# A change to a kernel

A Trainium2 kernel in raw Bass for eight cores. Each change is traced through the code before it is run; then its result is given, and at the end why.

## The inputs

From the reference program:

~~~python
kernel_name = 'mk_recurrent_d1_jaxref_1024_8783a4'
~~~

The reference program's inputs, by name, type and shape, before any split over the cores:

~~~text
L0_attn_x: float32 [8, 4096, 1024]
L0_attn_decay_logit: float32 [1024]
L0_attn_W: float32 [1024, 1024]
L0_attn_b: float32 [1024]
L0_attn_conv_w: float32 [1024, 1, 5]
L0_attn_conv_b: float32 [1024]
L0_ffn_cn_w1: float32 [1024, 1024]
L0_ffn_cn_b1: float32 [1024]
L0_ffn_cn_w2: float32 [1024, 512]
L0_ffn_cn_b2: float32 [512]
L0_ffn_cn_w3: float32 [512, 256]
L0_ffn_cn_b3: float32 [256]
L0_ffn_cn_w4: float32 [256, 1]
L0_ffn_cn_b4: float32 [1]
L0_ffn_gc_w1: float32 [1024, 512]
L0_ffn_gc_b1: float32 [512]
L0_ffn_gc_w2: float32 [512, 256]
L0_ffn_gc_b2: float32 [256]
L0_ffn_gc_w3: float32 [256, 1]
L0_ffn_gc_b3: float32 [1]
L0_ffn_adaptive_range: float32 [1]
~~~

## The kernel

This version passes the check below. Parts that the changes do not touch are left out, as marked.

~~~python
import numpy as np
from contextlib import ExitStack
import concourse.bass as bass
import concourse.mybir as mybir
from concourse.bass_utils import run_bass_kernel_spmd
F32 = mybir.dt.float32
BF16 = mybir.dt.bfloat16
AF = mybir.ActivationFunctionType
ALU = mybir.AluOpType
AX = mybir.AxisListType
P = 128
D = 1024
NCH = D // P
T = 4096
TT = 256
NT = T // TT
# ... lines 17 to 29 left out
SV_GB2 = 42
# ... lines 31 to 33 left out
SV = 88
def build_nc():
    nc = bass.Bass("TRN2", target_bir_lowering=False)
    xt = nc.dram_tensor("x_t", [NT, P, NCH * TT], F32, kind="ExternalInput").ap()
# ... lines 38 to 44 left out
    sv_h = nc.dram_tensor("svec", [P, SV], F32, kind="ExternalInput").ap()
    sr_h = nc.dram_tensor("srow", [1, 4], F32, kind="ExternalInput").ap()
    yt = nc.dram_tensor("y_t", [NT, P, NCH * TT], F32, kind="ExternalOutput").ap()
    scr = nc.dram_tensor("scr_stats", [NB * 2 * P], F32, kind="Internal").ap()
    uses = [0] * 8
    slot = {}
    held = [None] * 8
    def place(key, bank):
        slot[key] = (bank, uses[bank], held[bank])
# ... lines 54 to 60 stand in the diff
        place(("u", 0, j), (2 * j) % 6)
        place(("v", 0, j), (2 * j + 1) % 6)
    place(("l2", 0, 0, 0), 2)
    place(("l2", 0, 0, 1), 3)
    place(("l3", 0, 0), 4)
    place(("l4", 0, 0), 5)
    for d in range(4):
        place(("a", 0, d), d)
# ... lines 69 to 72 left out
    for k in range(NT):
# ... lines 74 to 78 left out
        place(("l2", k, 1, 0), 2)
        place(("l2", k, 1, 1), 3)
# ... lines 81 to 86 left out
        if k + 1 < NT:
            place(("l2", k + 1, 0, 0), 0)
            place(("l2", k + 1, 0, 1), 2)
        place(("l2", k, 2, 0), 1)
        place(("l2", k, 2, 1), 3)
# ... lines 92 to 97 left out
    with ExitStack() as ctx:
        e_ = ctx.enter_context
        def sb(name, shape, dt):
            return e_(nc.sbuf_tensor(name, shape, dt))
# ... lines 102 to 106 left out
        w2b = sb("w2b", [P, NCH, 512], BF16)
# ... lines 108 to 112 left out
        svec = sb("svec_s", [P, SV], F32)
        srb = sb("srb", [P, 4], F32)
        a_t = sb("a_t", [P, NCH], F32)
        a_s = sb("a_s", [P, NCH], F32)
        oma = sb("oma", [P, NCH], F32)
        bsum = sb("bsum", [P, NCH], F32)
        half_b = sb("half_b", [P, 2], F32)
        c0col = sb("c0col", [P, 1], F32)
        c1col = sb("c1col", [P, 1], F32)
# ... lines 122 to 127 stand in the diff
        bnst = sb("bnst", [P, 4, 2, 6], F32)
        sd = sb("sd", [P, NB], F32)
        stat = sb("stat", [P, NT, 2, 2], F32)
        mrT = [sb(f"mrT{i}", [P, 32], F32) for i in range(2)]
        rm = sb("rm", [P, NB], F32)
        rmsum = sb("rmsum", [P, 1], F32)
        MR = sb("MR", [P, 512], F32)
        xn = [sb(f"xn{i}", [P, NCH * TT], F32) for i in range(3)]
        xnb = [sb(f"xnb{i}", [P, NCH, TT + 4], BF16) for i in range(2)]
        scanb = sb("scanb", [P, NCH, TT], F32)
# ... lines 138 to 140 left out
        h1 = [sb(f"h1_{i}", [P, NCH, TT], BF16) for i in range(2)]
# ... lines 142 to 146 left out
        al2 = sb("al2", [P, TT], F32)
        be2 = sb("be2", [P, TT], F32)
        al3, be3 = kt
        sv_ = [sb(f"sret{i}", [P, NCH * TT], F32) for i in range(2)]
        Zb = sb("Zb", [P, NCH * TT], F32)
        Ss = sb("Ss", [P, NCH * TT], F32)
        xsum = sb("xsum", [P, 4, TT], BF16)
        xr = [sb(f"xr{i}", [P, NCH * TT], F32) for i in range(2)]
# ... lines 155 to 161 stand in the diff
            return t[:].rearrange("p (c t) -> p c t", c=NCH)
        def bl(t):
            return t[:].rearrange("p (b f) -> p b f", b=2)
        def by_tile(t):
            return t[:].rearrange("p (t b) -> p t b", b=2)
        def shared(k):
            return pre[:].rearrange("p a b t -> p (a b) t") if k == 0 else ct(Ss)
        s_small = sem("s_small")
# ... lines 170 to 182 left out
        s_xl = sem("s_xl")
        s_out = [sem(f"s_out{i}") for i in range(2)]
# ... lines 185 to 200 left out
        s_gd = sem("s_gd")
# ... lines 202 to 204 left out
        s_cast = sem("s_cast")
        s_halo = sem("s_halo")
# ... lines 207 to 214 left out
        s_h1 = [sem(f"s_h1_{i}") for i in range(3)]
# ... lines 216 to 221 left out
        s_ev = sem("s_ev")
        s_zm = sem("s_zm")
        s_out3 = sem("s_out3")
        s_tg = sem("s_tg")
        s_f2 = sem("s_f2")
        s_fin = sem("s_fin")
        block = e_(nc.Block())
        def emptied(key):
            if key == "gz":
                return s_gd, 2
# ... lines 232 to 234 left out
            if kind == "z":
                return s_gd, 1
# ... lines 237 to 242 left out
            if kind == "l2":
# ... lines 244 to 248 left out
            return s_ev, 4 * k + key[2] + 1
        @block.sync
        def _(sync):
            sync.dma_start(out=svec[:], in_=sv_h).then_inc(s_small, 16)
            sync.dma_start(out=srb[:], in_=sr_h.broadcast_to([P, 4])).then_inc(s_small, 16)
            def ring_load(i):
                if i >= 5:
                    sync.wait_ge(s_z, i - 4)
                sync.dma_start(out=ring[i % 5][:], in_=xr_h[i]).then_inc(s_rl[i % 5], 16)
            def x_load(k):
                sync.dma_start(out=xn[k % 3][:], in_=xt[k]).then_inc(s_x[k % 3], 16)
            def w_load(i):
                if i >= 2:
                    sync.wait_ge(s_wc, i - 1)
                sync.dma_start(out=sv_[i % 2][:], in_=wts_h[i]).then_inc(s_wst[i % 2], 16)
# ... lines 264 to 269 left out
            def mean_spread(k):
                sync.wait_ge(s_mr, 16 * (k - 1))
                sync.dma_start(out=ct(xn[k % 3]), in_=MR[:, 0:TT].unsqueeze(1).broadcast_to([P, NCH, TT])
# ... lines 273 to 285 left out
            ring_load(10)
            ring_load(11)
            w_load(3)
            for i in range(12, NT):
                ring_load(i)
            for h in range(2):
                sync.wait_ge(s_mrT, h + 1)
                dst = scr[h * 4096:(h + 1) * 4096].rearrange("(j i q) -> i j q", i=4, q=32)
# ... lines 294 to 300 stand in the diff
                    else:
                        sync.wait_ge(s_out3, k)
                    mean_spread(k + 2)
                if k + 3 < NT:
# ... lines 305 to 319 stand in the diff
            pool.memset(ident, 1.0).then_inc(s_id, 1)
            pool.wait_ge(s_id, 1)
            pool.affine_select(out=ident, in_=ident, pattern=[[1, P]], compare_op=ALU.is_equal, fill=0.0,
                               base=0, channel_multiplier=-1).then_inc(s_id, 1)
            pool.wait_ge(s_small, 32)
            for i in range(40):
                d = pool.affine_select(
                    out=diag[:, i, :],
                    in_=svec[:, SV_CW + i:SV_CW + i + 1].broadcast_to([P, P]),
# ... lines 329 to 331 left out
            def halo(k):
                if k + 1 < NT:
                    pool.wait_ge(s_xn, k + 2)
                    pool.tensor_copy(out=xnb[k % 2][:, :, TT + 2:TT + 4], in_=ct(xn[(k + 1) % 3])[:, :, 0:2])
                    if k >= 1:
                        pool.wait_ge(s_ev, 4 * k)
                    pool.tensor_copy(out=xnb[(k + 1) % 2][:, :, 0:2],
                                     in_=ct(xn[k % 3])[:, :, TT - 2:TT]).then_inc(s_halo, 1)
                else:
                    pool.wait_ge(s_ev, 4 * (k - 1))
                    pool.memset(xnb[k % 2][:, :, TT + 2:TT + 4], 0.0).then_inc(s_halo, 1)
            def add_x(k):
                pool.wait_ge(s_nm[k % 3], 16 * ((k - 2) // 3 + 1))
                pool.dma_start(out=xn[k % 3][:], in_=xt[k], accum_op=ALU.add).then_inc(s_xc[k % 3], 16)
            def add_residual(k):
                pool.wait_ge(s_fin, k + 1)
                pool.dma_start(out=xr[k % 2][:], in_=xt[k], accum_op=ALU.add).then_inc(s_xa[k % 2], 16)
            pool.memset(xnb[0][:, :, 0:2], 0.0)
            pool.wait_ge(s_r, 2)
            pool.dma_start(out=w2b[:], in_=w2_h).then_inc(s_w2, 16)
# ... lines 352 to 365 left out
        def _(act):
            act.wait_ge(s_small, 32)
            act.activation(out=a_t[:], in_=svec[:, SV_DL:SV_DL + 8], func=AF.Tanh, scale=0.5).then_inc(s_at, 1)
            def filled(key):
                b, before, _ = slot[key]
                act.wait_ge(s_full[b], before + 1)
                return pb[b]
            def root(g):
                a, b = 2 * GROUPS[g][0], 2 * GROUPS[g][-1] + 2
                act.wait_ge(s_ve, g + 1)
                act.activation(out=sd[:, a:b], in_=sd[:, a:b], func=AF.Sqrt).then_inc(s_sq, 1)
            def cast_x(k):
                act.wait_ge(s_xn, k + 1)
                act.activation(out=xnb[k % 2][:, :, 2:TT + 2], in_=ct(xn[k % 3]), func=AF.Copy).then_inc(s_cast, 1)
            def cast_scan(k):
                act.wait_ge(s_scan, k + 1)
                act.activation(out=svb[:], in_=scanb[:], func=AF.Copy).then_inc(s_sv, 1)
            def gelu_u(k, j):
                bank = filled(("u", k, j))
                for m in (0, 1):
                    act.activation(out=h1[1][:, 2 * j + m, :], in_=bank[:, m * TT:(m + 1) * TT], func=AF.Gelu,
                                   bias=svec[:, SV_B1 + 2 * j + m:SV_B1 + 2 * j + m + 1]).then_inc(s_h1[0], 1)
            def snap(k, j):
                act.wait_ge(s_sh, 4 * k + j + 1)
                if k >= 2:
                    act.wait_ge(s_uv, 4 * (k - 1) + j + 1)
                bank = pb[slot[("u", k, j)][0]]
                act.activation(out=shared(k)[:, 2 * j:2 * j + 2, :], in_=bank[:].rearrange("p (c t) -> p c t", c=2),
                               func=AF.Copy).then_inc(s_snap, 1)
            def keep_u(k, j):
                bank = filled(("u", k, j))
                if k >= 1:
                    act.wait_ge(s_pm, 8 * (k - 1) + 4 + j + 1)
                act.activation(out=Us[:, 2 * j:2 * j + 2, :], in_=bank[:].rearrange("p (c t) -> p c t", c=2),
                               func=AF.Copy).then_inc(s_ku, 1)
            def gelu_pre(k, c, j):
                n = 8 * k + 4 * (c - 1) + j
                act.wait_ge(s_pre, n + 1)
                for m in (0, 1):
                    act.activation(out=h1[0][:, 2 * j + m, :], in_=pre[:, n % 4, m, :], func=AF.Gelu,
                                   bias=svec[:, SV_B1 + 2 * j + m:SV_B1 + 2 * j + m + 1]).then_inc(s_h1[c], 1)
            def gelu2(k, c, d):
                bank = filled(("l2", k, c, d))
                for m in (0, 1):
                    e = 2 * d + m
                    act.activation(out=h2[c == 0][:, e, :], in_=bank[:, m * TT:(m + 1) * TT], func=AF.Gelu,
                                   bias=svec[:, SV_B2 + e:SV_B2 + e + 1]).then_inc(s_h2[c], 1)
            def gelu3(k, c):
                bank = filled(("l3", k, c))
                for m in (0, 1):
                    act.activation(out=h3[c == 0][:, m, :], in_=bank[:, m * TT:(m + 1) * TT], func=AF.Gelu,
                                   bias=svec[:, SV_B3 + m:SV_B3 + m + 1]).then_inc(s_h3[c], 1)
            def tanh_k(k, c):
                bank = filled(("l4", k, c))
                act.activation(out=tk[c][:], in_=bank[:, 0:TT], func=AF.Tanh, scale=0.5,
                               bias=half_b[:, 0:1]).then_inc(s_tk[c], 1)
            def evict(k, d):
                bank = filled(("a", k, d))
                if d == 0 and k >= 2:
                    act.wait_ge(s_fin, k - 1)
                for m in (0, 1):
                    e = 2 * d + m
                    a = act.activation(out=ct(sv_[k % 2])[:, e, :], in_=bank[:, m * TT:(m + 1) * TT],
                                       func=AF.Identity, bias=bsum[:, e:e + 1])
                a.then_inc(s_ev, 1)
            def tanh_out(k):
                act.wait_ge(s_out3, k + 1)
                act.activation(out=Zb[:], in_=Zb[:], func=AF.Silu).then_inc(s_tg, 1)
            act.wait_ge(s_set, 1)
            root(0)
            root(1)
            cast_x(0)
            root(2)
            for j in range(3):
                snap(0, j)
            gelu_u(0, 0)
            keep_u(0, 0)
            gelu_u(0, 1)
            keep_u(0, 1)
            snap(0, 3)
            root(3)
            for j in (2, 3):
                gelu_u(0, j)
                keep_u(0, j)
            root(4)
            cast_x(1)
            cast_scan(0)
            gelu2(0, 0, 0)
# ... lines 454 to 524 stand in the diff
            dve.tensor_scalar(out=a_s[:], in0=a_t[:], scalar1=0.5, scalar2=0.5, op0=ALU.mult, op1=ALU.add)
            dve.tensor_scalar(out=oma[:], in0=a_t[:], scalar1=-0.5, scalar2=0.5, op0=ALU.mult, op1=ALU.add)
            dve.wait_ge(s_small, 32)
            dve.scalar_tensor_tensor(out=bsum[:], in0=svec[:, SV_BATT:SV_BATT + 8], scalar=1.0,
                                     in1=svec[:, SV_CONVB:SV_CONVB + 8], op0=ALU.mult, op1=ALU.add)
            dve.tensor_scalar(out=half_b[:], in0=srb[:, 0:2], scalar1=0.5, scalar2=None, op0=ALU.mult)
            for cc in range(2):
                dve.tensor_copy(out=w4b[:, cc, :], in_=svec[:, SV_W4 + cc:SV_W4 + cc + 1].broadcast_to([P, P]))
                dve.tensor_copy(out=gw3b[:, cc, :], in_=svec[:, SV_G3 + cc:SV_G3 + cc + 1].broadcast_to([P, P]))
            dve.memset(ones_f[:], 1.0)
# ... lines 535 to 541 left out
            def stats(g):
                for i in GROUPS[g]:
                    dve.wait_ge(s_rl[i % 5], 16 * (i // 5 + 1))
                    for b in range(2):
                        for h in range(2):
                            n = dve.bn_stats(out=bnst[:, 2 * (i % 2) + b, h, :],
                                             in_=bl(ring[i % 5])[:, b, h * 512:(h + 1) * 512])
                n.then_inc(s_bn, 1)
                dve.wait_ge(s_bn, g + 1)
                for i in GROUPS[g]:
                    for b in range(2):
                        n = dve.bn_aggr(out=stat[:, i, :, b], in_=bnst[:, 2 * (i % 2) + b, :, :])
# ... lines 554 to 556 left out
                dve.tensor_scalar(out=by_tile(sd)[:, a:b, :], in0=stat[:, a:b, 1, :], scalar1=float(EPS),
                                  scalar2=None, op0=ALU.add).then_inc(s_ve, 1)
            def inverse(g):
                a, b = GROUPS[g][0], GROUPS[g][-1] + 1
                dve.wait_ge(s_sq, g + 1)
                dve.reciprocal(out=stat[:, a:b, 1, :], in_=by_tile(sd)[:, a:b, :]).then_inc(s_r, 1)
            def turn(h):
                dve.wait_ge(s_r, group_of(8 * h + 7) + 1)
                settle(dve.tensor_scalar(out=stat[:, 8 * h:8 * h + 8, 0, :], in0=stat[:, 8 * h:8 * h + 8, 0, :],
                                         scalar1=-1.0, scalar2=None, op0=ALU.mult))
                dve.transpose(out=mrT[h][:],
# ... lines 568 to 573 stand in the diff
                        n = 4 * k + 2 * b + s
                        i = dve.tensor_scalar(out=spread[:, n * P:(n + 1) * P], in0=ident,
                                              scalar1=stat[:, k, s, b:b + 1], scalar2=None, op0=ALU.mult)
                i.then_inc(s_spread, 1)
            def normalise(k):
                if k < 2:
                    x4 = xn[k % 3][:].rearrange("p (c b q) -> p c b q", c=NCH, b=2)
                    dve.wait_ge(s_full[4 + k], slot[("mr", k)][1] + 1)
                    mr4 = pb[4 + k][:].rearrange("p (b s q) -> p b s q", b=2, s=2)
                    dve.wait_ge(s_x[k % 3], 16)
                    dve.tensor_sub(out=x4, in0=x4,
                                   in1=mr4[:, :, 0, :].unsqueeze(1).broadcast_to([P, NCH, 2, P])).then_inc(s_ln1, 1)
                    dve.wait_ge(s_ln1, k + 1)
                    dve.tensor_mul(out=x4, in0=x4,
                                   in1=mr4[:, :, 1, :].unsqueeze(1).broadcast_to([P, NCH, 2, P])).then_inc(s_xn, 1)
                else:
                    dve.wait_ge(s_xc[k % 3], 16 * ((k - 2) // 3 + 1))
                    dve.tensor_mul(out=ct(xn[k % 3]), in0=ct(xn[k % 3]),
                                   in1=MR[:, TT:2 * TT].unsqueeze(1).broadcast_to([P, NCH, TT])).then_inc(s_xn, 1)
            def pair_sum(k):
                dve.wait_ge(s_cast, k + 1)
# ... lines 595 to 598 left out
            def v_part(k, j):
# ... lines 600 to 604 left out
                dve.tensor_sub(out=Vs[:, 2 * j:2 * j + 2, :], in0=shared(k)[:, 2 * j:2 * j + 2, :],
                               in1=pb[b][:].rearrange("p (c t) -> p c t", c=2)).then_inc(s_uv, 1)
            def scan(k):
                dve.wait_ge(s_xn, max(k + 1, 2))
                if k >= 1:
                    dve.wait_ge(s_sv, k)
                    dve.wait_ge(s_car, k)
                for c in range(NCH):
                    s = dve.tensor_tensor_scan(
                        out=scanb[:, c, :], data0=a_s[:, c:c + 1].broadcast_to([P, TT]),
                        data1=ct(xn[k % 3])[:, c, :], initial=carry[:, c:c + 1], op0=ALU.mult, op1=ALU.add)
                s.then_inc(s_scan, 1)
                dve.wait_ge(s_scan, k + 1)
                dve.tensor_copy(out=carry[:], in_=scanb[:, :, TT - 1]).then_inc(s_car, 1)
            def scale_w(i):
                dve.wait_ge(s_wst[i % 2], 16 * (i // 2 + 1))
                for b in range(2):
                    c = 2 * i + b
                    w = dve.tensor_scalar(out=wtsb[:, c, :], in0=bl(sv_[i % 2])[:, b, :],
                                          scalar1=oma[:, c:c + 1], scalar2=None, op0=ALU.mult)
                w.then_inc(s_wc, 1)
            def pair(t):
                return t[:].unsqueeze(1).broadcast_to([P, 2, TT])
            def whole(t):
                return t[:].unsqueeze(1).broadcast_to([P, NCH, TT])
            def coupling(c):
                return dve.tensor_scalar(out=tk[c][:], in0=tk[c][:], scalar1=c1col[:], scalar2=c0col[:],
                                         op0=ALU.mult, op1=ALU.add)
            def cycle1(k):
                dve.wait_ge(s_tk[0], k + 1)
                settle(coupling(0))
                def mul(j):
                    n = 8 * k + j
                    dve.wait_ge(s_uv, 4 * k + j + 1)
                    if k >= 1:
                        dve.wait_ge(s_h1[2], 8 * (k - 1) + 2 * j + 2)
                    dve.tensor_mul(out=pre[:, n % 4, :, :], in0=pair(tk[0]),
                                   in1=Vs[:, 2 * j:2 * j + 2, :]).then_inc(s_pm, 1)
                def add(j):
# ... lines 644 to 649 left out
                for j in range(4):
                    if j + 1 < 4:
                        mul(j + 1)
                    add(j)
            def cycle2(k):
# ... lines 655 to 658 left out
                settle(dve.tensor_scalar(out=al2[:], in0=kt[0][:], scalar1=-1.0, scalar2=1.0,
                                         op0=ALU.mult, op1=ALU.add))
                def mul(j):
                    n = 8 * k + 4 + j
                    dve.wait_ge(s_h1[1], 8 * k + 2 * j + 2)
# ... lines 664 to 666 left out
                def add(j):
                    n = 8 * k + 4 + j
                    dve.wait_ge(s_pm, n + 1)
                    dve.tensor_add(out=pre[:, n % 4, :, :], in0=pre[:, n % 4, :, :],
                                   in1=Vs[:, 2 * j:2 * j + 2, :]).then_inc(s_pre, 1)
                mul(0)
                for j in range(4):
# ... lines 674 to 687 stand in the diff
                dve.tensor_mul(out=ct(x), in0=whole(be3), in1=ct(x)).then_inc(s_zm, 1)
                dve.wait_ge(s_zm, k + 1)
                dve.tensor_add(out=ct(Zb)[:, 0:2, :], in0=ct(Zb)[:, 0:2, :], in1=ct(x)[:, 4:6, :])
                dve.tensor_sub(out=ct(Zb)[:, 2:4, :], in0=ct(Zb)[:, 2:4, :], in1=ct(x)[:, 6:8, :])
# ... lines 692 to 709 stand in the diff
            stats(1)
            inverse(1)
            spread_out(1)
            normalise(0)
            dve.wait_ge(s_w1, 16)
            dve.tensor_add(out=wy[:], in0=w1b[:, 0:4, :], in1=w1b[:, 4:8, :]).then_inc(s_wy, 1)
            dve.wait_ge(s_wy, 1)
# ... lines 717 to 723 left out
            scan(0)
# ... lines 725 to 740 left out
            for g in range(7, 10):
                stats(g)
                inverse(g)
            turn(1)
            dve.wait_ge(s_r, len(GROUPS))
            settle(dve.tensor_mul(out=by_tile(rm), in0=stat[:, :, 0, :], in1=stat[:, :, 1, :]))
            dve.reduce_sum(out=rmsum[:], in_=rm[:], axis=AX.X)
# ... lines 748 to 756 stand in the diff
            dve.wait_ge(s_ga, 3)
            settle(dve.tensor_mul(out=tgf[:, 1:2], in0=tgf[:, 0:1], in1=srb[:, 2:3]))
            dve.tensor_scalar(out=c0col[:], in0=tgf[:, 1:2], scalar1=0.7, scalar2=0.1, op0=ALU.mult, op1=ALU.add)
            settle(dve.tensor_scalar(out=c1col[:], in0=srb[:, 2:3], scalar1=0.3, scalar2=None, op0=ALU.mult))
# ... lines 761 to 780 stand in the diff
                b, _, before = slot[key]
                if before is not None:
                    pe.wait_ge(*emptied(before))
                return pb[b], s_full[b]
# ... lines 785 to 794 stand in the diff
                bank, full = empty(("mr", k))
                pe.wait_ge(s_spread, k + 1)
                for n in range(4):
                    i = pe.matmul(out=bank[:, n * P:(n + 1) * P], lhsT=ones_f[:],
                                  rhs=spread[:, (4 * k + n) * P:(4 * k + n + 1) * P], start=True, stop=True)
                i.then_inc(full, 1)
            def product(bank, j, parts, first=True, whole_bank=False):
                for m in (0, 1):
                    e = slice((2 * j + m) * P, (2 * j + m + 1) * P)
                    for n, (w, x) in enumerate(parts):
                        i = pe.matmul(out=bank[:, m * TT:(m + 1) * TT], lhsT=w[:, e], rhs=x,
                                      start=(first and n == 0 and not (whole_bank and m == 1)),
                                      stop=(n == len(parts) - 1), skip_group_check=whole_bank)
                return i
            def y_net(k, j):
                bank, full = empty(("v", k, j))
                x = xnb[k % 2]
                product(bank, j, [(wy[:, n, :], x[:, c, 2:TT + 2]) for n, c in enumerate((0, 1, 6, 7))]
                        ).then_inc(full, 1)
            def s_net(k, j):
                bank, _ = empty(("u", k, j))
                if j == 0:
                    pe.wait_ge(s_xs, k + 1)
                product(bank, j, [(w1b[:, c, :], xsum[:, n, :]) for n, c in enumerate((0, 1, 6, 7))],
                        whole_bank=True).then_inc(s_sh, 1)
            def u_net(k, j):
                bank, full = pb[slot[("u", k, j)][0]], s_full[slot[("u", k, j)][0]]
# ... lines 822 to 838 stand in the diff
                    for cc in range(4):
                        if m == 0 and cc % 2 == 0:
                            pe.wait_ge(s_h2[c], 4 * k + cc + 2)
                        i = pe.matmul(out=bank[:, m * TT:(m + 1) * TT], lhsT=w3b[:, cc, m * P:(m + 1) * P],
                                      rhs=h2[c == 0][:, cc, :], start=(cc == 0), stop=(cc == 3))
                i.then_inc(full, 1)
            def layer4(k, c):
                bank, full = empty(("l4", k, c))
                for cc in range(2):
                    pe.wait_ge(s_h3[c], 2 * k + cc + 1)
                    i = pe.matmul(out=bank[:, 0:TT], lhsT=w4b[:, cc, :], rhs=h3[c == 0][:, cc, :],
                                  start=(cc == 0), stop=(cc == 1))
                i.then_inc(full, 1)
            def attention(k, e):
                key = ("a", k, e // 2)
                bank, full = empty(key) if e % 2 == 0 else (pb[slot[key][0]], s_full[slot[key][0]])
                if e == 0:
                    pe.wait_ge(s_sv, k + 1)
                    pe.wait_ge(s_halo, k + 1)
                o = bank[:, (e % 2) * TT:(e % 2 + 1) * TT]
                for c in range(NCH):
                    pe.matmul(out=o, lhsT=wtsb[:, c, e * P:(e + 1) * P], rhs=svb[:, c, :],
                              start=(c == 0), stop=False)
                for t in range(5):
                    i = pe.matmul(out=o, lhsT=diag[:, e * 5 + t, :], rhs=xnb[k % 2][:, e, t:t + TT],
                                  start=False, stop=(t == 4))
                if e % 2 == 1:
                    i.then_inc(full, 1)
            pe.wait_ge(s_set, 1)
            spread_rows(0)
            z_sum(0)
            spread_rows(1)
            z_sum(1)
            z_sum(2)
            pe.wait_ge(s_w1, 16)
            pe.wait_ge(s_wy, 1)
            pe.wait_ge(s_cast, 1)
            for j in range(3):
                y_net(0, j)
                s_net(0, j)
            pe.wait_ge(s_wx, 1)
            u_net(0, 0)
            u_net(0, 1)
            z_sum(3)
            y_net(0, 3)
            s_net(0, 3)
            u_net(0, 2)
            u_net(0, 3)
            for i in range(4, 7):
                z_sum(i)
            pe.wait_ge(s_w2, 16)
            layer2(0, 0)
            pe.wait_ge(s_w3, 16)
            layer3(0, 0)
            layer4(0, 0)
            for i in range(7, 12):
# ... lines 895 to 916 stand in the diff
            for m in range(4):
                for c in range(NCH):
# ... lines 919 to 925 stand in the diff
            for m in range(2):
                for c in range(4):
# ... lines 928 to 968 stand in the diff
    x = np.asarray(inputs["L0_attn_x"], dtype=np.float32)
    W = np.asarray(inputs["L0_attn_W"], dtype=np.float32)
    svec = np.zeros((P, SV), dtype=np.float32)
    def col_layout(v, nch):
        return np.ascontiguousarray(np.asarray(v, dtype=np.float32).reshape(nch, P).T)
    svec[:, SV_DL:SV_DL + 8] = col_layout(inputs["L0_attn_decay_logit"], 8)
    svec[:, SV_BATT:SV_BATT + 8] = col_layout(inputs["L0_attn_b"], 8)
    svec[:, SV_CONVB:SV_CONVB + 8] = col_layout(inputs["L0_attn_conv_b"], 8)
    svec[:, SV_B1:SV_B1 + 8] = col_layout(inputs["L0_ffn_cn_b1"], 8)
    svec[:, SV_B2:SV_B2 + 4] = col_layout(inputs["L0_ffn_cn_b2"], 4)
    svec[:, SV_B3:SV_B3 + 2] = col_layout(inputs["L0_ffn_cn_b3"], 2)
    svec[:, SV_GB1:SV_GB1 + 4] = col_layout(inputs["L0_ffn_gc_b1"], 4)
    svec[:, SV_GB2:SV_GB2 + 2] = col_layout(inputs["L0_ffn_gc_b2"], 2)
    cw = np.asarray(inputs["L0_attn_conv_w"], np.float32).reshape(D, 5)
    svec[:, SV_CW:SV_CW + 40] = cw.reshape(NCH, P, 5).transpose(1, 0, 2).reshape(P, 40)
    svec[:, SV_W4:SV_W4 + 2] = col_layout(inputs["L0_ffn_cn_w4"], 2)
    svec[:, SV_G3:SV_G3 + 2] = col_layout(inputs["L0_ffn_gc_w3"], 2)
# ... lines 986 to 992 left out
    common = {
# ... lines 994 to 1000 left out
        "svec": svec,
# ... lines 1002 to 1014 left out
    for r in res.results:
        yt = np.asarray(r["y_t"]).reshape(NT, P, NCH, TT).transpose(2, 1, 0, 3)
        outs.append(yt.reshape(D, T).T)
    out = np.stack(outs, axis=0)
    return np.ascontiguousarray(out).astype(np.float32)
~~~

## The check

Each version is built for the chip and then run in the instruction-level simulator with its race detector on. The run must end, and the outputs must be finite and agree with the reference within bounds. A version can fail by a data race, a semaphore race, a deadlock, NaN or inf, wrong values, a read of memory that it has not written, or a refusal by the build. The simulator fills memory that was never written with NaN and refuses most reads of bytes that still belong to an earlier tile.

## Change 1, to the kernel above

~~~diff
--- before.py
+++ after.py
@@ -54,7 +54,6 @@
         uses[bank] += 1
         held[bank] = key
     held[6] = ("z", 0)
-    held[7] = ("z", 1)
     place(("mr", 0), 4)
     place(("mr", 1), 5)
     for j in range(4):
@@ -122,6 +121,7 @@
         tgf = sb("tgf", [P, 2], F32)
         carry = sb("carry", [P, NCH], F32)
         ones_f = sb("ones_f", [P, P], F32)
+        sel = sb("sel", [P, 4], F32)
         gcvb = sb("gcvb", [P, NCH], BF16)
         gch1b = sb("gch1b", [P, 4], BF16)
         gch2b = sb("gch2b", [P, 2], BF16)
@@ -155,7 +155,7 @@
         pb = [e_(nc.psum_tensor(f"pb{i}", [P, 512], F32)) for i in range(8)]
         gw1b = sv_[1][:].bitcast(BF16).rearrange("p (c m) -> p c m", c=NCH)
         ring = [xr[0], xr[1], Zb, Ss, xn[2]]
-        z_row = scanb[0:1].rearrange("p c t -> p (c t)")
+        z_sb = scanb[:, 0, :]
         spread = scanb[:].rearrange("p c t -> p (c t)")
         ident = Us[:, 0, 0:P]
         def ct(t):
@@ -294,7 +294,7 @@
                 for i in range(4):
                     sync.dma_start(out=dst[i], in_=mrT[h][32 * i:32 * i + 32, :]).then_inc(s_scr, 16)
             mr_load(2)
-            for k in range(NT + 1):
+            for k in range(NT):
                 if k + 2 < NT:
                     if k == 0:
                         sync.wait_ge(s_z, 15)
@@ -305,15 +305,18 @@
                     mr_load(k + 3)
                 if k == NT - 1:
                     sync.wait_ge(s_out3, NT - 2)
-                    sync.dma_start(out=xn[(NT - 2) % 3 - 1][:], in_=xt[NT - 1]).then_inc(s_xl, 16)
-                if k == NT:
-                    sync.wait_ge(s_fin, NT)
-                elif k >= 1:
+                    sync.dma_start(out=xn[(NT - 3) % 3][:], in_=xt[NT - 1]).then_inc(s_xl, 16)
+                if k >= 1:
                     sync.wait_ge(s_xa[(k - 1) % 2], 16 * ((k - 1) // 2 + 1))
-                if k >= 1:
                     sync.dma_start(out=yt[k - 1], in_=xr[(k - 1) % 2][:]).then_inc(s_out[(k - 1) % 2], 16)
+            for h in range(2):
+                sync.wait_ge(s_fin, NT + h)
+                sync.dma_start(
+                    out=yt[NT - 1].rearrange("p (g h f) -> p g h f", g=2, h=2)[:, :, h, :],
+                    in_=xr[(NT - 1) % 2][:].rearrange("p (g h f) -> p g h f", g=2, h=2)[:, :, h, :]
+                ).then_inc(s_out[(NT - 1) % 2], 16)
             sync.wait_ge(s_out[0], 16 * (NT // 2))
-            sync.wait_ge(s_out[1], 16 * (NT // 2))
+            sync.wait_ge(s_out[1], 16 * (NT // 2 + 1))
         @block.gpsimd
         def _(pool):
             pool.dma_start(out=w1b[:], in_=w1_h).then_inc(s_w1, 16)
@@ -454,71 +457,75 @@
             gelu2(0, 0, 1)
             gelu3(0, 0)
             tanh_k(0, 0)
-            for g in range(5, 10):
+            for g in range(5, 8):
                 root(g)
             evict(0, 0)
             evict(0, 1)
+            root(8)
+            evict(0, 2)
+            root(9)
+            act.activation(out=gch2b[:, 0:1], in_=svec[:, SV_GB2:SV_GB2 + 1], func=AF.Gelu)
             bank = filled("g1")
             for m in range(4):
                 a = act.activation(out=gch1b[:, m:m + 1], in_=bank[:, m:m + 1], func=AF.Gelu,
                                    bias=svec[:, SV_GB1 + m:SV_GB1 + m + 1])
             a.then_inc(s_ga, 1)
-            evict(0, 2)
             bank = filled("g2")
             for m in range(2):
                 a = act.activation(out=gch2b[:, m:m + 1], in_=bank[:, m:m + 1], func=AF.Gelu,
                                    bias=svec[:, SV_GB2 + m:SV_GB2 + m + 1])
             a.then_inc(s_ga, 1)
-            evict(0, 3)
             bank = filled("g3")
             act.activation(out=tgf[:, 0:1], in_=bank[:, 0:1], func=AF.Tanh, scale=0.5,
                            bias=half_b[:, 1:2]).then_inc(s_ga, 1)
+            evict(0, 3)
             for k in range(NT):
-                gelu_pre(k, 1, 0)
+                for j in range(4):
+                    gelu_pre(k, 1, j)
                 if k >= 1:
                     evict(k, 0)
-                gelu_pre(k, 1, 1)
-                if k >= 1:
                     evict(k, 1)
-                gelu_pre(k, 1, 2)
-                gelu_pre(k, 1, 3)
-                if k >= 1:
-                    evict(k, 2)
                     if k + 1 < NT:
                         cast_x(k + 1)
                 gelu2(k, 1, 0)
                 gelu2(k, 1, 1)
                 gelu3(k, 1)
-                if k >= 1:
+                tanh_k(k, 1)
+                if k >= 1:
+                    evict(k, 2)
+                    tanh_out(k - 1)
                     evict(k, 3)
-                tanh_k(k, 1)
-                if k >= 1:
-                    tanh_out(k - 1)
                 if k + 1 < NT:
-                    for j in range(3):
+                    for j in range(4):
                         snap(k + 1, j)
+                    gelu_pre(k, 2, 0)
                     gelu_u(k + 1, 0)
-                    snap(k + 1, 3)
-                    gelu_u(k + 1, 1)
-                for j in range(4):
-                    gelu_pre(k, 2, j)
-                    if k + 1 < NT:
-                        keep_u(k + 1, j)
-                        if j < 2:
-                            gelu_u(k + 1, j + 2)
-                if k + 1 < NT:
+                    keep_u(k + 1, 0)
+                    gelu_pre(k, 2, 1)
+                    for j in range(1, 4):
+                        gelu_u(k + 1, j)
+                    keep_u(k + 1, 1)
+                    gelu_pre(k, 2, 2)
+                    gelu_pre(k, 2, 3)
                     gelu2(k + 1, 0, 0)
+                    keep_u(k + 1, 2)
+                    keep_u(k + 1, 3)
                     gelu2(k + 1, 0, 1)
                     cast_scan(k + 1)
-                gelu2(k, 2, 0)
+                    gelu3(k + 1, 0)
+                    gelu2(k, 2, 0)
+                    tanh_k(k + 1, 0)
+                else:
+                    for j in range(4):
+                        gelu_pre(k, 2, j)
+                    gelu2(k, 2, 0)
                 gelu2(k, 2, 1)
-                if k + 1 < NT:
-                    gelu3(k + 1, 0)
                 gelu3(k, 2)
-                if k + 1 < NT:
-                    tanh_k(k + 1, 0)
                 tanh_k(k, 2)
-            tanh_out(NT - 1)
+            for h in range(2):
+                act.wait_ge(s_out3, NT + h)
+                z = ct(Zb).rearrange("p (g h d) t -> p g h d t", g=2, h=2)[:, :, h, :, :]
+                act.activation(out=z, in_=z, func=AF.Silu).then_inc(s_tg, 1)
         @block.vector
         def _(dve):
             dve.wait_ge(s_at, 1)
@@ -568,6 +575,8 @@
                               in_=stat[:, 8 * h:8 * h + 8, :, :].rearrange("p t s b -> p (t s b)")).then_inc(s_mrT, 1)
             def spread_out(k):
                 dve.wait_ge(s_id, 2)
+                if k == 0:
+                    dve.tensor_copy(out=sel[:], in_=ident[:, 0:P:32])
                 dve.wait_ge(s_r, group_of(k) + 1)
                 for b in range(2):
                     for s in range(2):
@@ -674,14 +683,15 @@
                     if j + 1 < 4:
                         mul(j + 1)
                     add(j)
-            def rotate(k):
-                x = xn[k % 3]
+            def coefficients(k):
                 dve.wait_ge(s_tk[2], k + 1)
                 settle(coupling(2))
                 dve.tensor_mul(out=kt[0][:], in0=tk[2][:], in1=be2[:])
                 settle(dve.tensor_mul(out=kt[1][:], in0=tk[2][:], in1=al2[:]))
                 dve.tensor_sub(out=al3[:], in0=al2[:], in1=kt[0][:])
                 settle(dve.tensor_add(out=be3[:], in0=be2[:], in1=kt[1][:]))
+            def rotate(k):
+                x = xn[k % 3]
                 dve.tensor_mul(out=ct(Zb), in0=whole(al3), in1=ct(x))
                 dve.wait_ge(s_halo, k + 1)
                 dve.wait_ge(s_cast, k + 1)
@@ -692,18 +702,37 @@
                 dve.tensor_sub(out=ct(Zb)[:, 4:6, :], in0=ct(Zb)[:, 4:6, :], in1=ct(x)[:, 0:2, :])
                 dve.tensor_add(out=ct(Zb)[:, 6:8, :], in0=ct(Zb)[:, 6:8, :],
                                in1=ct(x)[:, 2:4, :]).then_inc(s_out3, 1)
+            def rotate_half(k, h):
+                x = xn[k % 3]
+                u, w = slice(2 * h, 2 * h + 2), slice(4 + 2 * h, 6 + 2 * h)
+                both = [ct(b).rearrange("p (g h d) t -> p g h d t", g=2, h=2)[:, :, h, :, :] for b in (Zb, x)]
+                def four(b):
+                    return b[:].unsqueeze(1).unsqueeze(1).broadcast_to([P, 2, 2, TT])
+                dve.tensor_mul(out=both[0], in0=four(al3), in1=both[1])
+                dve.wait_ge(s_halo, k + 1)
+                dve.wait_ge(s_cast, k + 1)
+                dve.tensor_mul(out=both[1], in0=four(be3), in1=both[1]).then_inc(s_zm, 1)
+                dve.wait_ge(s_zm, k + 1 + h)
+                first, second = (ALU.add, ALU.subtract) if h == 0 else (ALU.subtract, ALU.add)
+                dve.tensor_tensor(out=ct(Zb)[:, u, :], in0=ct(Zb)[:, u, :], in1=ct(x)[:, w, :], op=first)
+                dve.tensor_tensor(out=ct(Zb)[:, w, :], in0=ct(Zb)[:, w, :], in1=ct(x)[:, u, :],
+                                  op=second).then_inc(s_out3, 1)
+            def finish_half(k, h):
+                dve.wait_ge(s_tg, k + 1 + h)
+                dve.wait_ge(s_ev, 4 * k + 4)
+                g, s, x, o = [ct(b).rearrange("p (g h d) t -> p g h d t", g=2, h=2)[:, :, h, :, :]
+                              for b in (Zb, sv_[k % 2], xn[(k - 2) % 3], xr[k % 2])]
+                dve.tensor_mul(out=g, in0=g, in1=s).then_inc(s_f2, 1)
+                dve.wait_ge(s_f2, h + 1)
+                dve.wait_ge(s_xl, 16)
+                dve.wait_ge(s_out[k % 2], 16 * (k // 2))
+                dve.tensor_add(out=o, in0=g, in1=x).then_inc(s_fin, 1)
             def finish(k):
                 dve.wait_ge(s_tg, k + 1)
                 dve.wait_ge(s_ev, 4 * k + 4)
                 if k >= 2:
                     dve.wait_ge(s_out[k % 2], 16 * (k // 2))
-                if k + 1 < NT:
-                    dve.tensor_mul(out=xr[k % 2][:], in0=Zb[:], in1=sv_[k % 2][:]).then_inc(s_fin, 1)
-                else:
-                    dve.tensor_mul(out=Zb[:], in0=Zb[:], in1=sv_[k % 2][:]).then_inc(s_f2, 1)
-                    dve.wait_ge(s_f2, 1)
-                    dve.wait_ge(s_xl, 16)
-                    dve.tensor_add(out=xr[k % 2][:], in0=Zb[:], in1=xn[(NT - 2) % 3 - 1][:]).then_inc(s_fin, 1)
+                dve.tensor_mul(out=xr[k % 2][:], in0=Zb[:], in1=sv_[k % 2][:]).then_inc(s_fin, 1)
             stats(0)
             inverse(0)
             spread_out(0)
@@ -748,9 +777,7 @@
             dve.wait_ge(s_sv, 1)
             dve.wait_ge(s_car, 1)
             dve.wait_ge(s_z, NT)
-            for h in range(2):
-                i = dve.tensor_copy(out=z_row[:, h * 512:(h + 1) * 512], in_=pb[6 + h][0:1, :])
-            i.then_inc(s_gd, 1)
+            dve.tensor_copy(out=z_sb, in_=pb[6][:, 0:256]).then_inc(s_gd, 1)
             dve.wait_ge(s_full[4], slot["gz"][1] + 1)
             dve.tensor_scalar(out=gcvb[:], in0=pb[4][:, 0:8], scalar1=pb[4][:, 8:9], scalar2=float(1.0 / T),
                               op0=ALU.add, op1=ALU.mult).then_inc(s_gd, 1)
@@ -761,20 +788,24 @@
             for k in range(NT):
                 cycle1(k)
                 if k >= 1:
+                    coefficients(k - 1)
                     rotate(k - 1)
                 if k + 1 < NT:
                     pair_sum(k + 1)
                 cycle2(k)
                 if k + 1 < NT:
+                    scan(k + 1)
                     for j in range(4):
                         v_part(k + 1, j)
-                    scan(k + 1)
                 if k + 2 < NT:
                     normalise(k + 2)
                 if k >= 1:
                     finish(k - 1)
-            rotate(NT - 1)
-            finish(NT - 1)
+            coefficients(NT - 1)
+            rotate_half(NT - 1, 0)
+            rotate_half(NT - 1, 1)
+            finish_half(NT - 1, 0)
+            finish_half(NT - 1, 1)
         @block.tensor
         def _(pe):
             def empty(key):
@@ -785,10 +816,11 @@
             def z_sum(i):
                 pe.wait_ge(s_r, group_of(i) + 1)
                 for b in range(2):
-                    for h in range(2):
+                    for q in range(4):
                         n = 2 * i + b
-                        m = pe.matmul(out=pb[6 + h][0:1, :], lhsT=stat[:, i, 1, b:b + 1],
-                                      rhs=bl(ring[i % 5])[:, b, h * 512:(h + 1) * 512],
+                        m = pe.matmul(out=pb[6][32 * q:32 * q + 32, 0:256],
+                                      lhsT=stat[:, i, 1, b:b + 1].broadcast_to([P, 32]),
+                                      rhs=bl(ring[i % 5])[:, b, q * 256:(q + 1) * 256],
                                       start=(n == 0), stop=(n == NB - 1))
                 m.then_inc(s_z, 1)
             def spread_rows(k):
@@ -822,17 +854,19 @@
                 pe.wait_ge(s_snap, 4 * k + j + 1)
                 product(bank, j, [(w1b[:, c, :], xnb[k % 2][:, c, 2:TT + 2]) for c in range(2, 6)],
                         first=False, whole_bank=True).then_inc(full, 1)
+            def layer2_half(k, c, d):
+                bank, full = empty(("l2", k, c, d))
+                for m in (0, 1):
+                    e = 2 * d + m
+                    for cc in range(NCH):
+                        if e == 0 and cc % 2 == 0:
+                            pe.wait_ge(s_h1[c], 8 * k + cc + 2)
+                        i = pe.matmul(out=bank[:, m * TT:(m + 1) * TT], lhsT=w2b[:, cc, e * P:(e + 1) * P],
+                                      rhs=h1[c == 0][:, cc, :], start=(cc == 0), stop=(cc == NCH - 1))
+                i.then_inc(full, 1)
             def layer2(k, c):
-                for d in range(2):
-                    bank, full = empty(("l2", k, c, d))
-                    for m in (0, 1):
-                        e = 2 * d + m
-                        for cc in range(NCH):
-                            if e == 0 and cc % 2 == 0:
-                                pe.wait_ge(s_h1[c], 8 * k + cc + 2)
-                            i = pe.matmul(out=bank[:, m * TT:(m + 1) * TT], lhsT=w2b[:, cc, e * P:(e + 1) * P],
-                                          rhs=h1[c == 0][:, cc, :], start=(cc == 0), stop=(cc == NCH - 1))
-                    i.then_inc(full, 1)
+                layer2_half(k, c, 0)
+                layer2_half(k, c, 1)
             def layer3(k, c):
                 bank, full = empty(("l3", k, c))
                 for m in (0, 1):
@@ -895,22 +929,19 @@
                 z_sum(i)
             pe.wait_ge(s_wc, 4)
             pe.wait_ge(s_diag, 1)
-            attention(0, 0)
-            attention(0, 1)
+            for e in range(4):
+                attention(0, e)
             z_sum(12)
             z_sum(13)
-            attention(0, 2)
-            attention(0, 3)
-            for i in range(14, NT):
-                z_sum(i)
+            attention(0, 4)
+            attention(0, 5)
+            z_sum(14)
+            z_sum(15)
             bank, full = empty("gz")
             pe.wait_ge(s_gd, 1)
-            for c in range(NCH):
-                pe.matmul(out=bank[:, c:c + 1], lhsT=z_row[:, c * P:(c + 1) * P], rhs=ones_f[0:1, 0:1],
-                          start=True, stop=True)
+            for h in range(2):
+                pe.matmul(out=bank[:, h:NCH:2], lhsT=z_sb[:, h * P:(h + 1) * P], rhs=sel[:], start=True, stop=True)
             pe.matmul(out=bank[:, 8:9], lhsT=ones_f[:], rhs=rmsum[:], start=True, stop=True).then_inc(full, 1)
-            attention(0, 4)
-            attention(0, 5)
             bank, full = empty("g1")
             pe.wait_ge(s_gd, 2)
             pe.wait_ge(s_g1, 16)
@@ -919,7 +950,6 @@
                     i = pe.matmul(out=bank[:, m:m + 1], lhsT=gw1b[:, c, m * P:(m + 1) * P],
                                   rhs=gcvb[:, c:c + 1], start=(c == 0), stop=(c == NCH - 1))
             i.then_inc(full, 1)
-            attention(0, 6)
             bank, full = empty("g2")
             pe.wait_ge(s_ga, 1)
             pe.wait_ge(s_g2, 16)
@@ -928,41 +958,47 @@
                     i = pe.matmul(out=bank[:, m:m + 1], lhsT=gw2b[:, c, m * P:(m + 1) * P],
                                   rhs=gch1b[:, c:c + 1], start=(c == 0), stop=(c == 3))
             i.then_inc(full, 1)
-            attention(0, 7)
             bank, full = empty("g3")
             pe.wait_ge(s_ga, 2)
             for c in range(2):
                 i = pe.matmul(out=bank[:, 0:1], lhsT=gw3b[:, c, :], rhs=gch2b[:, c:c + 1],
                               start=(c == 0), stop=(c == 1))
             i.then_inc(full, 1)
+            attention(0, 6)
+            attention(0, 7)
             for k in range(NT):
-                if k >= 1:
-                    for e in range(6):
+                cut = [0, 4, 5, 6] if k + 1 < NT else [0, 4, 4, 4]
+                if k >= 1:
+                    for e in range(cut[0], cut[1]):
                         attention(k, e)
                 layer2(k, 1)
                 if k >= 1:
-                    attention(k, 6)
+                    for e in range(cut[1], cut[2]):
+                        attention(k, e)
                 layer3(k, 1)
                 if k >= 1:
-                    attention(k, 7)
+                    for e in range(cut[2], cut[3]):
+                        attention(k, e)
                 layer4(k, 1)
+                if k >= 1:
+                    for e in range(cut[3], NCH):
+                        attention(k, e)
                 if k + 1 < NT:
                     pe.wait_ge(s_cast, k + 2)
-                    for j in range(3):
+                    for j in range(4):
+                        s_net(k + 1, j)
+                    for j in range(4):
+                        u_net(k + 1, j)
+                    for j in range(4):
                         y_net(k + 1, j)
-                        s_net(k + 1, j)
-                    u_net(k + 1, 0)
-                    y_net(k + 1, 3)
-                    s_net(k + 1, 3)
-                    for j in range(1, 4):
-                        u_net(k + 1, j)
                     layer2(k + 1, 0)
-                layer2(k, 2)
+                layer2_half(k, 2, 0)
                 if k + 1 < NT:
                     layer3(k + 1, 0)
-                layer3(k, 2)
+                layer2_half(k, 2, 1)
                 if k + 1 < NT:
                     layer4(k + 1, 0)
+                layer3(k, 2)
                 layer4(k, 2)
     return nc
 def kernel(**inputs):
~~~

### Trace

1. The hunks in order.
- Placement: `held[7]` dropped.
- `sel` [128,4] F32 added; `z_row` becomes `z_sb = scanb[:, 0, :]`.
- Sync: loop of NT trips, last tile stored in two halves on `s_out[1]`.
- ACT: prologue and main loop reordered, a warm-up Gelu into `gch2b`, last Silu halved (`s_tg`).
- DVE: `sel` copy, `coefficients` split out, `rotate_half`/`finish_half` (`s_zm`, `s_out3`, `s_f2`, `s_fin`), one z copy, `scan` before `v_part`.
- PE: `z_sum` in four quadrants of bank 6, new `gz` product, `layer2_half`, nets and attention reordered.

2. Bank 7. The old `z_sum` wrote `pb[6 + h]`; the new one writes only `pb[6]`. No early write to bank 7 remains, so its first user needs no wait. Bank 6 keeps `("z", 0)`, emptied at `s_gd` 1, which the single copy increments.

3. `z_sum` operands. For q=0..3 the output is partitions 32q..32q+31, columns 0:256 (1 KiB, inside one bank). The stationary operand is [128,32] by step 0, the moving one [128,256]. Start partitions 0/32/64/96 are the column tiles. Could `start` of q=1 destroy q=0? The Trainium skill's PSUM page gives the zero region as bank × quadrants written, so four groups in four quadrants stay independent. The 32 outputs fill each quadrant, so `pb[6][:, 0:256]` is fully written.

4. `gz` values. Row 32q of `z_sb` holds channels 256q..256q+255, so chunk c=2q+h sits at columns h·128. `ident[:, 0:P:32]` gives `sel[p,j]=1` only at p=32j. The product puts `z_sb[32j, h*128+m]` into column h+2j: chunk 2j+h. Columns 0..7 are each written once, with 8:9 apart; no group accumulates across them, so the repeated `start=True` loses nothing.

5. `sel` and `z_sb` ordering. `sel` is copied after `s_id` 2, in `spread_out(0)`, ahead of `keep_u(0, 0)`, which overwrites `ident` only after u(0,0), which needs normalise(0) further down DVE. PE reads `sel` after `s_gd` 1, from a much later DVE instruction. `z_sb` is written after `s_sv` 1 and `s_car` 1; `scan(1)` rewrites `scanb` after DVE has waited for the `gz` full count.

6. Roots against attention. Evict(0,0) and (0,1) now follow root(7); PE reaches attention(0,0) after z_sum(11). The `bnst` slot index `2 * (i % 2) + b` allows at most two tiles per group, and there are ten groups (0..9). Groups 8 and 9 therefore hold at most tiles 12..15, so tile 11 is in group 7 or lower. Evict(0,2) needs z_sum(13); group 9 holds at most 14 and 15, so tile 13 needs at most root(8), which comes first. Ring load 15 waits for `s_z` 11, met by z_sum(10). No cycle.

7. Gate stages. The warm-up writes `gch2b[:, 0:1]` from loaded `svec`; ACT rewrites it before `s_ga` reaches 2, the count PE waits for. Evict(0,3) after g3 matches attention(0,6..7) after g3. The banks of g1..g3 are left out.

8. Are the u banks distinct, now that PE issues four `s_net` before any `u_net`? The placement for k+1 is left out. In the old ACT loop, `snap(k + 1, 3)` preceded `keep_u(k + 1, 0)`. If s_net 3 shared a bank with u0 and waited for that keep, the old code would hang; so u3 does not reuse u0's bank on that release. A u in an earlier v's bank cannot be excluded from the printed lines.

9. Middle trip k=5, ACT. Four gelu_pre(5,1), evict 0 and 1, cast_x(6), gelu2, gelu3, tanh; PE issues attention 0..3, layer2, 4, layer3, 5, layer4, 6, 7. Attention 4 may need evict(5,0), which precedes gelu2(5,1,0) on ACT. Evict 2 waits for attention 5, issued before layer4. tanh_out(4) waits `s_out3` 5, from rotate(4), which runs before cycle2(5). All forward.

10. Second half of that trip. cycle2(5) needs tanh_k(5,1) and gelu_pre(5,1) only. keep_u(6,j) waits `s_pm` 44+j+1, from cycle2's mul(j). scan(6) needs `s_sv` 6, from the previous trip. v_part follows and needs snaps and y_net, while likely, its banks being left out, y_net at most waits for earlier v_parts. gelu2(6,0,0) precedes keep_u 2 and 3; its bank is 0, and this is safe if the holder is u0, u1 or a v. That holder is unprinted.

11. Reused buffers. gelu_pre(5,2) rewrites `h1[0]` after gelu2(5,1,1) proves layer2(5,1) done. `tk[0]` is rewritten by tanh_k(6,0) after gelu_pre(5,2,3), hence after cycle2(5). `svb` is rewritten after evict(5,3), the last reader. `layer2_half(k, 2, 1)` needs no own `s_h1` wait, as half 0 waited for 8k+8. layer4(6,0) now precedes layer3(5,2); their banks are left out.

12. Last tile, values. For h=0 the view takes chunks 0,1,4,5: Zb 0:2 adds x 4:6 and Zb 4:6 subtracts x 0:2. For h=1, Zb 2:4 subtracts x 6:8 and 6:8 adds x 2:4. These are the original signs. Each operand of the two multiplies is [128,2,2,256], three free dims, as normalise already has.

13. Last tile, counts. `s_out3` is 15 after rotate(14), then 16, 17; ACT waits 16, 17. `s_zm` waits 16, 17. `s_tg` is 15 after tanh_out(14), then 16, 17; DVE waits 16, 17. `s_f2` 1, 2. `s_fin` is 15, then 16, 17; sync waits 16, 17. `s_out[1]` gets 7 + 2 stores, 144 = 16·9. DVE waits 112 before any half store starts. `xn[13 % 3] = xn[1]` is the same buffer as `xn[2 - 1]`, loaded after `s_out3` 14, and `finish_half` reads `xn[1]` too. The last rotate uses `xn[0]`. Silu on half 0 and rotate on half 1 touch different chunks.

14. No failure follows from printed lines. The riskiest change is the s, u, y regrouping; the old order of snap 3 before keep_u 0 closes its u0/u3 case, and unseen bank assignments leave a residual deadlock risk. The forecast is that the version passes.

Verdict before the run: it passes the check (chance of passing: 79 in 100).

### Result

The version passed the check. It also gave the right result on a Trainium2 chip.

## Why change 1 passed

A near version read memory that it had not written, or went out of bounds:

~~~text
RuntimeError: Attempt to read data for sbuf tensor sel (id: 27) accessed memory that's uninitialized
~~~

From that version to this one:

~~~diff
--- before.py
+++ after.py
@@ -576,4 +576,6 @@
             def spread_out(k):
                 dve.wait_ge(s_id, 2)
+                if k == 0:
+                    dve.tensor_copy(out=sel[:], in_=ident[:, 0:P:32])
                 dve.wait_ge(s_r, group_of(k) + 1)
                 for b in range(2):
~~~

The gate product gained an operand that no load fills: `sel`, allocated as `sel = sb("sel", [P, 4], F32)` and read in `lhsT=z_sb[:, h * P:(h + 1) * P], rhs=sel[:]`. Its only printed writer is `dve.tensor_copy(out=sel[:], in_=ident[:, 0:P:32])`, under `if k == 0:` in `spread_out`.

The near version differs only by lacking those two lines. The simulator then refused the read: "sbuf tensor sel (id: 27) accessed memory that's uninitialized". The message names the tensor, not the instruction; the printed reader is that matmul. The check's rule decides it: a plain matmul's read of bytes never written, as here, is refused.

The copy must also come at the right time. Its source `ident` is complete after `dve.wait_ge(s_id, 2)`, which stands just above. `ident` is `Us[:, 0, 0:P]`, and `keep_u(0, 0)` overwrites it only after u(0,0), which needs `normalise(0)`, later on the Vector queue. PE reads `sel` after `pe.wait_ge(s_gd, 1)`, and that count comes from the later Vector copy into `z_sb`.

The content fits too: columns 0, 32, 64 and 96 of the identity pick one row from each of the four quadrants, which the new `z_sum` fills with 256 channels each, and `bank[:, h:NCH:2]` puts block 2j+h in its column.

The trace in hindsight. The forecast was right. Step 5 decided it: it found the writer of `sel`, the wait on `s_id` before it and the `s_gd` wait before the PE read; step 4 checked the values. Step 14 named another place as riskiest, though the near version broke at `sel`.

One clause is false by the printed lines: step 11 calls evict(5,3) the last reader of `svb`, but `evict` reads the PSUM bank; the reader is the matmul in attention(5,7), whose full count evict(5,3) waits for, so the order it claims still holds. The counts recomputed agree: 45+j for `s_pm`, 144 for `s_out[1]`, 16 and 17 for the last halves.

Steps 8 and 10 rested on left-out bank placements; "y_net at most waits for earlier v_parts" and cycle2's "only" were not shown by printed lines. Step 7 left the g1 to g3 banks open, and step 11 those of layers 3 and 4. The pass settles these doubts as far as the check goes, and the chip run gave the right result.

To carry over. When a change adds an on-chip constant as a matmul operand, find the instruction that fills it, check that its source is complete and not yet overwritten, and check that the reader's wait comes from that queue after the fill.
